# A change to a kernel

A Trainium2 kernel in raw Bass. Each change is traced through the code before it is run; then its result is given, and at the end why.

## The inputs

The reference program's inputs, by name, type and shape:

~~~text
x: float32 [625, 768]
src: int32 [20625]
dst: int32 [20625]
L0_gnn_W: float32 [768, 768]
L0_gnn_b: float32 [768]
L0_mix_W_qkv: float32 [768, 2304]
L0_mix_W_proj: float32 [768, 768]
L0_mix_b_proj: float32 [768]
L0_mix_proj_mat: float32 [266, 64]
L0_ffn_gate_w: float32 [768, 16]
L0_ffn_gate_b: float32 [16]
L0_ffn_fc1_w: float32 [16, 768, 1536]
L0_ffn_fc1_b: float32 [16, 1536]
L0_ffn_ln_w: float32 [16, 1536]
L0_ffn_ln_b: float32 [16, 1536]
L0_ffn_fc2_w: float32 [16, 1536, 768]
L0_ffn_fc2_b: float32 [16, 768]
~~~

## The kernel

This version passes the check below. Parts that the changes do not touch are left out, as marked.

~~~python
import math
from contextlib import ExitStack
import concourse.bass as bass
from concourse import mybir
F32 = mybir.dt.float32
F32R = mybir.dt.float32r
BF16 = mybir.dt.bfloat16
F16 = mybir.dt.float16
I32 = mybir.dt.int32
U32 = mybir.dt.uint32
ALU = mybir.AluOpType
ACT = mybir.ActivationFunctionType
AX = mybir.AxisListType
N, D = 625, 768
TP, NT = 125, 5
C = D // 128
EDGES = 20625
ET = EDGES // TP
BUCKETS = NT * NT
# ... lines 20 to 28 left out
H, HD, M = 12, 64, 266
MAIN = 256
TAIL = M - MAIN
# ... lines 32 to 34 left out
E, F = 16, 1536
FC = F // 128
# ... lines 37 to 40 left out
BLOCKS = NT + (E - 1) + (N * TOPK - (E - 1)) // SLOTS
TW = BLOCKS + 2
ROUND = 12582912.0
EXPERT, LAST_OF, NEW_BEFORE = range(3)
# ... lines 45 to 55 left out
def beside(n, third):
    return ET_TILES * (3 * (n - FIRST_BESIDE) + third) // (3 * (LAST_BESIDE - FIRST_BESIDE))
class Chain:
    def __init__(self, eng, sem, base=0):
        self.eng, self.sem, self.base, self.n = eng, sem, base, 0
    def __call__(self, ins):
        ins.then_inc(self.sem, 1)
        self.n += 1
        self.eng.wait_ge(self.sem, self.base + self.n)
def row(v):
    return v.rearrange("(a n) -> a n", a=1)
def rsqrt(dve, link, y, v, eps, half, tmp):
# ... lines 68 to 70 left out
    for _ in range(3):
        if v.shape[-1] == 1:
            link(dve.scalar_tensor_tensor(out=tmp, in0=y, scalar=half, in1=y, op0=ALU.mult, op1=ALU.mult))
        else:
            link(dve.tensor_tensor(tmp, y, y, ALU.mult))
            link(dve.tensor_tensor(tmp, tmp, half, ALU.mult))
        link(dve.scalar_tensor_tensor(out=y, in0=tmp, scalar=1.5, in1=y, op0=ALU.subtract, op1=ALU.mult))
def gps_kernel(nc, x, src, dst, gnn_w, gnn_b, w_qkv, w_proj, b_proj, proj_mat, gate_w, gate_b,
               fc1_w, fc1_b, ln_w, ln_b, fc2_w, fc2_b, out, xn2_dram, table_dram,
               edge_dram, region_dram, bias1_dram, bias2_dram):
    ctx = ExitStack()
    with ctx:
        base0 = (nc.sbuf_base + 31) // 32 * 32
        def at(name, offset, shape, dt=F32):
            return nc.alloc_sbuf_tensor_at(name, shape, dt, offset=base0 + offset)
        KB6 = F * 4
        w1hi = at("w1hi", 0, [128, C, F], F32R)
        w1lo = at("w1lo", 6 * KB6, [128, C, F], F32R)
        w2hi = at("w2hi", 12 * KB6, [128, FC, D], F32R)
        w2lo = at("w2lo", 18 * KB6, [128, FC, D], F32R)
        w1raw = at("w1raw", 6 * KB6, [128, C, F])
        w2raw = at("w2raw", 18 * KB6, [128, FC, D])
        LOOP = 27 * KB6
        xg = at("xg", LOOP, [128, D])
        xthi = at("xthi", LOOP + 3072, [128, C, 128], F32R)
        xtlo = at("xtlo", LOOP + 6144, [128, C, 128], F32R)
        hid = at("hid", LOOP + 9216, [128, F])
        hthi = at("hthi", LOOP + 15360, [128, FC, 128], F32R)
        htlo = at("htlo", LOOP + 21504, [128, FC, 128], F32R)
        ysb = at("ysb", LOOP + 27648, [128, D])
        endhi = at("endhi", 0, [128, FC, 128], F32R)
        endlo = at("endlo", 6144, [128, FC, 128], F32R)
        SMALL = LOOP + 30720 + 3104
        wraw = {"k": at("wk", 0, [128, C, D]), "v": at("wv", 18432, [128, C, D]),
                "q": at("wq", 150016, [128, C, D]), "h": at("wg", 55296, [128, C, D])}
        wlow = {"k": at("wklo", 0, [128, C, D], F32R), "v": at("wvlo", 18432, [128, C, D], F32R),
                "q": at("wqlo", 150016, [128, C, D], F32R), "h": at("wglo", 55296, [128, C, D], F32R)}
# ... lines 108 to 120 left out
        xn = at("xn", 162560, [TP, NT, D])
        xhi = at("xhi", 88832, [128, C, N + 1], F32R)
        xlo = at("xlo", 73728, [128, C, N + 1], F32R)
        ao = at("ao", 88832, [TP, NT, D])
        hs = at("hs", 89088, [TP, NT, D])
        xn2 = at("xn2", 73728, [TP, NT, D])
# ... lines 127 to 132 left out
        hrow = at("hrow", 168448, [TP, NT, D])
        wp = at("wp", 150016, [128, C, D])
        xs = at("xs", 184320, [TP, NT, D])
# ... lines 136 to 142 left out
        bias2 = at("bias2", 28864, [TP, 2, D], F32)
        iota_n = at("iota_n", 183808, [128, TP], F16)
        sq = at("sq", 193536, [128, 2, N])
        ehot = at("ehot", 104192, [TP, BUCKETS, ET], BF16)
# ... lines 147 to 153 stand in the diff
            size = 2 if dt in (BF16, F16) else 4
            t = at(name, m0, shape, dt)
            m0 += (math.prod(shape[1:]) * size + 31) // 32 * 32
# ... lines 157 to 175 left out
        def rt(name, shape, dt=F32):
            nonlocal r0
            size = 4 if dt != BF16 else 2
            t = at(name, r0, shape, dt)
            r0 += (math.prod(shape[1:]) * size + 31) // 32 * 32
            return t
        cmp1 = rt("cmp1", [TP, NT, E, E], BF16)
        cmp2 = rt("cmp2", [TP, NT, E, E], BF16)
        bcmp = rt("bcmp", [128, TW, E])
        sc = rt("sc", [TP, NT, E])
        pr = rt("pr", [TP, NT, E])
        mx = rt("mx", [TP, NT])
        rank = rt("rank", [TP, NT, E])
        comb = rt("comb", [TP, NT, E])
        member = rt("member", [TP, NT, E], BF16)
        pos = rt("pos", [TP, NT, E])
        quo = rt("quo", [TP, NT, E])
        pick = rt("pick", [TP, 2, NT, E])
        slotf = rt("slotf", [TP, TOPK, NT])
        total = rt("total", [128, NT, E])
        nblk = rt("nblk", [128, E])
        base = rt("base", [128, E])
        btmp = rt("btmp", [128, E, E])
        biota_i = rt("biota_i", [128, TW], I32)
        biota = rt("biota", [128, TW])
        bsum = rt("bsum", [128, TW])
# ... lines 202 to 208 stand in the diff
        s0 = SMALL
        def small(name, shape, dt=F32):
            nonlocal s0
            size = 2 if dt in (BF16, F16) else 4
            t = at(name, s0, shape, dt)
            s0 += (math.prod(shape[1:]) * size + 31) // 32 * 32
            return t
        assert SMALL >= 184320 + NT * D * 4
        ident = small("ident", [128, 128])
        lnwb = small("lnwb", [128, 2, E, FC])
        lnw, lnb = lnwb[:, 0, :, :], lnwb[:, 1, :, :]
        src_i = at("src_i", s0, [TP, 2, ET], I32)
        ef = at("ef", s0 + 1344, [TP, 2, ET])
# ... lines 222 to 228 stand in the diff
        lnmv = at("lnmv", s0 + 1728, [TP, NT, 2])
        lnrs = at("lnrs", s0 + 1792, [TP, 5, NT])
        sel2 = at("sel2", s0 + 3488, [128, WIDE + 10])
        diag = at("diag", s0 + 2496, [TAILS, H])
        dinv = at("dinv", s0 + 2752, [TP, 5, NT])
        kmax = at("kmax", s0 + 2880, [128, 16])
        rden = at("rden", s0 + 2592, [TP, 2, 6])
        prefix = at("prefix", s0 + 2944, [TP, 128], BF16)
        onesb = at("onesb", s0 + 3200, [TP, 128], BF16)
        kmax5 = kmax[0:TP, 4:4 + 2 * NT]
        s0 += 4096
        table = small("table", [128, TW, 2], I32)
        shared = small("shared", [128, NT, 2], I32)
        sharedf = small("sharedf", [128, NT])
        pair = at("pair", s0, [TP, TOPK, NT, 2], I32)
        slot = at("slot", s0 + 160, [TP, TOPK, NT], U32)
        tri = at("tri", s0 + 256, [128, E, E], BF16)
        s0 += 768
        btab = small("btab", [128, 3, TW + 1], I32)
        st6 = small("st6", [128, 3, 6])
        mv = small("mv", [128, 2])
        rs = small("rs", [128, 4])
        gidx = small("gidx", [128, 1], U32)
        sidx = small("sidx", [128, 2], U32)
        xpad = small("xpad", [128, C])
        ones = small("ones", [128, WIDE])
        assert base0 + s0 <= nc.sbuf_usable_end, (base0 + s0, nc.sbuf_usable_end)
        banks = ctx.enter_context(nc.psum_tensor("banks", [128, 8 * 512], F32))
        bank = [banks[:, 512 * b:512 * b + 512] for b in range(8)]
        hid_ps = bank[0:3]
        tr_ps = bank[3:6]
        y_ps = bank[6:8]
# ... lines 261 to 310 left out
        groups([("at",) + k for k in T8], R8)
# ... lines 312 to 322 left out
        groups([("gate", 0)], [5])
# ... lines 324 to 329 left out
        groups([("gate", 1)], [7])
# ... lines 331 to 334 left out
        def fill(pe, key):
# ... lines 336 to 347 left out
        def sems(names):
            return [sem(n) for n in names.split()]
        ld_x = [sem(f"ld_x{i}") for i in range(NT)]
        ld_idx, ld_bias, ld_proj, ld_gate, ld_ln, ld_wp, ld_eb, ld_gb, ld_table, ld_edges, ld_offs, ld_bf = sems(
            "ld_idx ld_bias ld_proj ld_gate ld_ln ld_wp ld_eb ld_gb ld_table ld_edges ld_offs ld_bf")
        st_x1 = [sem(f"st_x1_{i}") for i in range(NT)]
        st_xn2 = [sem(f"st_xn2_{i}") for i in range(NT)]
        st_padrow, st_pad, st_slot, st_epad, st_offs, st_bias = sems(
# ... lines 356 to 368 stand in the diff
        ld_w1 = [sem(f"ld_w1_{u}") for u in range(C)]
        ld_w2 = [sem(f"ld_w2_{u}") for u in range(C)]
        w1_hi, w2_hi, w1_lo, w2_lo, w1_lo_pool, w2_lo_pool, w1_used, w2_used = sems(
            "w1_hi w2_hi w1_lo w2_lo w1_lo_pool w2_lo_pool w1_used w2_used")
        gidx_ok, gathered, x_turned, xthi_ok, xtlo_ok = sems("gidx_ok gathered x_turned xthi_ok xtlo_ok")
        fc1_ok, gelu_ok, ln_own, ln_ok, h_turned, v_scaled, hthi_ok, htlo_ok = sems(
            "fc1_ok gelu_ok ln_own ln_ok h_turned v_scaled hthi_ok htlo_ok")
        fc2_ok, y_ok, sidx_ok, scattered = sems("fc2_ok y_ok sidx_ok scattered")
# ... lines 377 to 382 left out
        def turn_tokens(pe, name, rows, ready):
            for kind, k in T8:
                ps = fill(pe, (name, kind, k))
                if kind == "c":
# ... lines 387 to 392 left out
                filled(last, (name, kind, k))
        def take_turned(act, name, to):
            for kind, k in T8:
                ps = read(act, (name, kind, k))
                if kind == "c":
# ... lines 398 to 402 left out
                emptied(ins, (name, kind, k))
        def all_turned(eng, name):
            for kind, k in T8:
                taken(eng, (name, kind, k))
# ... lines 407 to 414 left out
        def split_low(dve, name, s):
            dve.wait_ge(half_hi, HALVES.index((name, s)) + 1)
            dve.tensor_tensor(wlow[name][:, :, 384 * s:384 * s + 384], wraw[name][:, :, 384 * s:384 * s + 384],
                              high_half(name, s)[:, :, :].bitcast(F32), ALU.subtract).then_inc(half_lo, 1)
# ... lines 419 to 429 left out
        def split_lo(eng, second, e, units):
            mine = eng.engine == mybir.EngineType.Pool
            low = (w2_lo_pool if mine else w2_lo) if second else (w1_lo_pool if mine else w1_lo)
            for u in units:
                if pools(second, u) == mine:
                    eng.wait_ge(w2_hi if second else w1_hi, C * e + u + 1)
                    eng.tensor_tensor(unit(w2lo if second else w1lo, second, u), unit(w2raw if second else w1raw, second, u),
                                      unit(w2hi if second else w1hi, second, u).bitcast(F32), ALU.subtract).then_inc(low, 1)
# ... lines 438 to 444 left out
        def entry(eng, r, j, top):
            return eng.value_load(btab[0:1, r, bass.ds(j, 1)], min_val=0, max_val=top)
        def block_count(eng, r, less):
            return eng.value_load(btab[0:1, r, TW:TW + 1], min_val=NT + E - 1 - less, max_val=BLOCKS - less)
        def with_first(eng, j, do):
            with eng.If(entry(eng, LAST_OF, j, 1)):
                do(eng, False, entry(eng, EXPERT, j + 1, E - 1))
        def with_second(eng, j, do):
            with eng.If(entry(eng, NEW_BEFORE, j, 1)):
                do(eng, True, entry(eng, EXPERT, j - 1, E - 1))
# ... lines 455 to 460 left out
        def _(sp):
# ... lines 462 to 467 left out
            def load_qkv(name, a):
                sp.dma_start(wraw[name][:, :, :], w_qkv.rearrange("(c p) n -> p c n", c=C)[:, :, a:a + D]).then_inc(ld_w[name], 16)
            load_qkv("v", 2 * D)
            load_qkv("k", D)
            sp.wait_ge(epad_ok, 1)
            sp.dma_start(edge_dram.rearrange("(p w) a -> p w a", p=128), epad[:, :, :].bitcast(I32)).then_inc(st_epad, 16)
            sp.dma_start(bias_f[:, 0:F // 8], fc1_b.rearrange("e (j c) -> (e j) c", j=8)).then_inc(ld_bf, 16)
            sp.dma_start(bias_f[:, F // 8:], fc2_b.rearrange("e (j c) -> (e j) c", j=8)).then_inc(ld_bf, 16)
            done(sp, ("xt", "l", 4))
            sp.wait_ge(eslot_ok, 2)
            load_qkv("q", 0)
# ... lines 479 to 486 stand in the diff
                    sp.dma_start(xs[a:b, i, :], x[TP * i + a:TP * i + b, :]).then_inc(ld_x[i], 16)
            sp.dma_start(wp[:, :, :], w_proj.rearrange("(c p) n -> p c n", c=C)).then_inc(ld_wp, 16)
            fc1_units = fc1_w.rearrange("e (c p) n -> e p c n", c=C)
            fc2_units = fc2_w.rearrange("e (c p) n -> e p c n", c=FC)
            def load(second, e, u):
                if second:
                    sp.dma_start(w2raw[:, 2 * u:2 * u + 2, :], fc2_units[bass.ds(e, 1), :, 2 * u:2 * u + 2, :]
                                 .rearrange("a p c n -> (a p) c n")).then_inc(ld_w2[u], 16)
                else:
                    sp.dma_start(w1raw[:, u, :], fc1_units[bass.ds(e, 1), :, u, :]
# ... lines 497 to 500 left out
            sp.dma_start(bias2[:, 0, :], row(gnn_b).broadcast_to([TP, D])).then_inc(ld_bias, 16)
            sp.dma_start(bias2[:, 1, :], row(b_proj).broadcast_to([TP, D])).then_inc(ld_bias, 16)
# ... lines 503 to 505 left out
            for u in range(3):
                load(True, 0, u)
            sp.dma_start(xn2_dram[N:N + 1, :].rearrange("a (p c) -> (a p) c", p=128), xpad[:, :]).then_inc(st_padrow, 16)
# ... lines 509 to 518 stand in the diff
            sp.dma_start(gateb[:, :], row(gate_b).broadcast_to([TP, E])).then_inc(ld_gb, 16)
            sp.wait_ge(route_const, 2)
            sp.dma_start(table_dram.rearrange("(p w) a -> p w a", p=128), padt[:, :, :]).then_inc(st_pad, 16)
            for i in range(NT):
# ... lines 523 to 533 left out
            nb = sp.value_load(btab[0:1, LAST_OF, TW:TW + 1], min_val=NT + E - 1, max_val=BLOCKS)
            def load_first(j):
                with sp.If(entry(sp, LAST_OF, j, 1)):
                    e = entry(sp, EXPERT, j + 1, E - 1)
                    for u in range(C):
                        sp.wait_ge(w1_used, C * j + u + 1)
                        load(False, e, u)
            def load_second(j):
# ... lines 542 to 548 stand in the diff
                load_first(j)
            load_second(nb)
        @block.gpsimd
        def _(pool):
            pool.iota(iota_i[:, :], [[1, TP]], base=0, channel_multiplier=0)
            pool.iota(etile_i[:, :], [[1, 2]], base=0, channel_multiplier=2).then_inc(iota_ok, 1)
# ... lines 555 to 563 left out
            pool.memset(xlo[:, :, N:N + 1].bitcast(F32), 0.0).then_inc(const_ok, 1)
            pool.wait_ge(const_ok, 1)
            pool.affine_select(out=ident[:, :], in_=ident[:, :], compare_op=ALU.not_equal, fill=1.0, base=0,
                               pattern=[[-1, 128]], channel_multiplier=1)
            pool.affine_select(out=prefix[:, :], in_=prefix[:, :], compare_op=ALU.is_ge, fill=0.0, base=-1,
                               pattern=[[1, 128]], channel_multiplier=-1)
            pool.affine_select(out=tri[:, :, :], in_=tri[:, :, :], compare_op=ALU.is_ge, fill=0.0, base=-1,
                               pattern=[[1, E], [-1, E]], channel_multiplier=0)
            pool.affine_select(out=diag[:, :], in_=diag[:, :], compare_op=ALU.is_ge, fill=0.0, base=0,
                               pattern=[[-TAIL, H]], channel_multiplier=1)
            pool.memset(sel2[0:64, 10:11], 0.5).then_inc(const_ok, 1)
            pool.wait_ge(const_ok, 2)
            pool.memset(sel2[64:128, 11:12], 0.5).then_inc(const_ok, 1)
            pool.wait_ge(const_ok, 3)
            pool.affine_select(out=diag[:, :], in_=diag[:, :], compare_op=ALU.is_ge, fill=0.0, base=TAIL - 1,
                               pattern=[[TAIL, H]], channel_multiplier=-1).then_inc(const_ok, 1)
            pool.wait_ge(const_ok, 4)
            pool.wait_ge(st_epad, 16)
            for k in range(ET):
                for n, (a, b) in enumerate(HALVES_OF_EDGES):
                    if k == a:
                        pool.wait_ge(eslot_ok, n + 1)
                if k >= IN_FLIGHT:
                    pool.wait_ge(st_edges[k % IN_FLIGHT], 16 * (k // IN_FLIGHT))
                pool.indirect_dma_start(out=edge_dram, out_offset=bass.IndirectOffsetOnAxis(ap=eslot[:, k:k + 1], axis=0),
# ... lines 589 to 595 stand in the diff
            pool.tensor_copy(sharedf[:, :], shared[:, :, 0]).then_inc(shared_rows, 1)
            pool.wait_ge(shared_rows, 3)
            pool.affine_select(out=sharedf[:, :], in_=sharedf[:, :], compare_op=ALU.is_ge, fill=float(N), base=TP - 1,
                               pattern=[[0, NT]], channel_multiplier=-1).then_inc(shared_rows, 1)
            pool.wait_ge(shared_rows, 4)
            pool.tensor_copy(shared[:, :, 0], sharedf[:, :]).then_inc(shared_rows, 1)
            done(pool, ("pj", NT - 1, 1))
            pool.memset(gatew[:, C * E:], 0.0).then_inc(gate_pad, 1)
            pool.wait_ge(h_scaled, NT)
# ... lines 605 to 613 stand in the diff
            pool.iota(pair[:, :, :, 0], [[0, TOPK], [TP, NT]], base=0, channel_multiplier=1).then_inc(route_const, 2)
            pool.memset(xg[:, :], 0.0).then_inc(xt_zero, 1)
            pool.wait_ge(shared_rows, 5)
# ... lines 617 to 623 left out
            pool.sem_inc(gidx_ok, NT - 1)
            def gather(b):
                pool.tensor_copy(gidx[:, 0:1], table[:, bass.ds(b, 1), 0]).then_inc(gidx_ok, 1)
                pool.wait_ge(gidx_ok, b)
                pool.sem_inc(passed, 1)
                pool.indirect_dma_start(out=xg[:, :], out_offset=None, in_=xn2_dram,
                                        in_offset=bass.IndirectOffsetOnAxis(ap=gidx[:, 0:1], axis=0)).then_inc(gathered, 16)
# ... lines 631 to 633 left out
            def take_slots(j):
                pool.tensor_copy(sidx[:, :], table[:, bass.ds(j - 1, 1), :].rearrange("p w a -> p (w a)")).then_inc(sidx_ok, 1)
            def scatter(j):
                pool.wait_ge(sidx_ok, j)
                pool.wait_ge(y_ok, j + 1)
                pool.sem_inc(passed, 1)
                pool.indirect_dma_start(out=out, out_offset=bass.IndirectOffsetOnAxis(ap=sidx[:, 0:1], axis=0),
# ... lines 641 to 643 left out
            def low_beside_gelu(j):
                def do(eng, second, e):
                    eng.wait_ge(fc1_ok, 3 * j + 1)
# ... lines 647 to 662 left out
            for k in range(TOPK):
                for i in range(NT):
                    pool.indirect_dma_start(
                        out=table_dram, out_offset=bass.IndirectOffsetOnAxis(ap=slot[:, k, i:i + 1], axis=0),
# ... lines 667 to 673 left out
            gather_after(3)
            scatter(3)
            take_shared(4)
# ... lines 677 to 693 stand in the diff
            pool.wait_ge(gathered, 16 * end)
        @block.vector
        def _(dve):
            link = Chain(dve, dve_own)
            def norm(rows, to, p, own):
                width = rows.shape[-1]
                step = 512 if width % 512 == 0 else 384
                parts = width // step
# ... lines 702 to 704 left out
                dve.sem_inc(passed, 1)
                own(dve.bn_aggr(mv[0:p, :], st6[0:p, 0:parts, :]))
                rsqrt(dve, own, rs[0:p, 3:4], mv[0:p, 1:2], LN_EPS, rs[0:p, 1:2], rs[0:p, 2:3])
                return dve.tensor_scalar(to, rows, mv[0:p, 0:1], rs[0:p, 3:4], ALU.subtract, ALU.mult)
# ... lines 709 to 714 left out
            link(dve.tensor_scalar(eq[:, :, :], eq[:, :, :], ROUND, ROUND, ALU.add, ALU.subtract))
# ... lines 716 to 722 left out
            def run(a, b):
                hot = ehot[:, a:b, :].rearrange("p b k -> p (b k)")
                return dve.tensor_tensor_scan(erun[:, a:b, :].rearrange("p b k -> p (b k)"),
                                              ones[0:TP, 0:1].broadcast_to([TP, (b - a) * ET]), hot,
                                              0.0 if a == 0 else erun[:, a - 1, ET - 1:ET], ALU.mult, ALU.add)
            def bucket_totals():
                link(dve.tensor_copy(elast[:, :], erun[:, :, ET - 1]))
                dve.tensor_copy(etot[:, 0:1], elast[:, 0:1])
                dve.tensor_tensor(etot[:, 1:BUCKETS], elast[:, 1:BUCKETS], elast[:, 0:BUCKETS - 1], ALU.subtract).then_inc(etot_ok, 1)
            def edge_slots():
                ps = read(dve, ("er", 0))
                link(dve.tensor_scalar(etiles[:, :], ps[:, 32:32 + BUCKETS], 1.0 / 128, 127.0 / 128 - 0.5 + 0.5 / 128, ALU.mult, ALU.add))
                link(dve.tensor_scalar(etiles[:, :], etiles[:, :], ROUND, ROUND, ALU.add, ALU.subtract))
                link(dve.tensor_tensor_scan(eend[:, :], ones[:, 0:BUCKETS], etiles[:, :], 0.0, ALU.mult, ALU.add))
                link(dve.tensor_tensor(efrom[:, :], eend[:, :], etiles[:, :], ALU.subtract))
# ... lines 738 to 740 left out
                link(dve.tensor_tensor(efrom[0:TP, 1:BUCKETS], efrom[0:TP, 1:BUCKETS], elast[:, 0:BUCKETS - 1], ALU.subtract))
            def slots_of(a, b):
# ... lines 743 to 749 left out
                link(dve.tensor_scalar(base_of, base_of, ROUND, ROUND, ALU.add, ALU.subtract))
                link(dve.scalar_tensor_tensor(out=value, in0=base_of, scalar=-EDGE_RANGE, in1=value, op0=ALU.mult, op1=ALU.add))
                link(dve.tensor_scalar(quo_of, value, 1.0 / 128, -0.5 - 0.5 / 128, ALU.mult, ALU.add))
                link(dve.tensor_scalar(quo_of, quo_of, ROUND, ROUND, ALU.add, ALU.subtract))
# ... lines 754 to 757 left out
            def tile_regions():
                link(dve.tensor_tensor(etcmp[:, :, :], eend[:, :].unsqueeze(1).broadcast_to([128, 2, BUCKETS]),
                                       etile[:, :].unsqueeze(2).broadcast_to([128, 2, BUCKETS]), ALU.is_le))
# ... lines 761 to 764 left out
                link(dve.tensor_scalar(quarter, quarter, ROUND, ROUND, ALU.add, ALU.subtract))
                link(dve.tensor_scalar(quarter, quarter, 512.0 - 4 * TP, None, ALU.mult))
                link(dve.scalar_tensor_tensor(out=at_column, in0=region, scalar=float(TP), in1=quarter, op0=ALU.mult, op1=ALU.add))
                dve.tensor_copy(eoffs[:, :], at_column).then_inc(eoffs_ok, 1)
# ... lines 769 to 778 stand in the diff
                dve.tensor_tensor(oh[:, n % RING, :, :, :], iota_r[:, :, :].unsqueeze(1).broadcast_to([128, BATCH, TP, 2]),
                                  ecode[:, BATCH * n:BATCH * n + BATCH, :].unsqueeze(2).broadcast_to([128, BATCH, TP, 2]),
                                  ALU.is_equal).then_inc(oh_ready, 1)
# ... lines 782 to 786 left out
            def x_lower(kind, k):
                dve.wait_ge(xhi_ok, T8.index((kind, k)) + 1)
                ps = bank[plan[("xt", kind, k)][0]]
                if kind == "c":
                    ins = dve.tensor_tensor(xlo[:, k, 0:4 * TP], ps[:, 0:4 * TP], xhi[:, k, 0:4 * TP].bitcast(F32), ALU.subtract)
                else:
                    n = min(C, k + 4) - k
                    ins = dve.tensor_tensor(xlo[:, k:k + n, 4 * TP:N], ps[:, 0:n * TP].rearrange("p (c t) -> p c t", t=TP),
                                            xhi[:, k:k + n, 4 * TP:N].bitcast(F32), ALU.subtract)
                emptied(ins, ("xt", kind, k))
# ... lines 797 to 799 left out
            dve.sem_inc(passed, 1)
# ... lines 801 to 809 left out
            dve.wait_ge(const_ok, 1)
            link(run(0, 8))
            for kind, k in T8[:C]:
                x_lower(kind, k)
            split_low(dve, "h", 0)
            for kind, k in T8[C:]:
                x_lower(kind, k)
# ... lines 817 to 830 left out
            def square(name, o):
# ... lines 832 to 836 left out
                elif n >= 2:
                    dve.wait_ge(sq_used, n - 1 if n <= C else n - 2)
                of = kt if name == "k" else qt
                dve.tensor_tensor(sq[:, n % 2, :], of[:, o, :], of[:, o, :], ALU.mult).then_inc(sq_ok, 1)
# ... lines 841 to 858 left out
            dve.tensor_scalar(nbias[:, 2, :], nbias[:, 0, :], -1.0, kmax[0:TP, 1:2], ALU.mult, ALU.subtract).then_inc(kbias_ok, 1)
# ... lines 860 to 870 left out
            def q_bias(i, p):
# ... lines 872 to 876 left out
                dve.tensor_tensor(nbias[:, 3, n:n + 2], nbias[:, 3, n:n + 2], nbias[:, 1, n:n + 2],
                                  ALU.subtract).then_inc(qbias_ok, 1)
            def q_features(i, g):
# ... lines 880 to 884 left out
                dve.tensor_scalar(q1tail[:, i % 2, heads, :], q1[i % 2][:, heads, MAIN:M], FEAT_EPS, ratio,
                                  ALU.add, ALU.mult).then_inc(q1_ok, 1)
            squares_to(("sqq", 0), 1)
            taken(dve, ("sqq", 0))
            for g in range(2):
                ps = read(dve, ("kvt", g))
                dve.wait_ge(const_ok, 4)
# ... lines 892 to 917 left out
            dve.tensor_copy(iota_r[:, :, :], iota_n[:, :].unsqueeze(2).broadcast_to([128, TP, 2])).then_inc(iota_r_ok, 1)
# ... lines 919 to 952 left out
            for n in range(1, COUNT_BANKS, 2):
                width = min(4, BUCKETS - 4 * n) * TP
                dve.tensor_copy(adj[:, 4 * TP * n:4 * TP * n + width], bank[n][0:TP, 0:width]).then_inc(adj_ok, 1)
# ... lines 956 to 975 left out
            def x1_and_norm(i):
# ... lines 977 to 982 left out
                dve.sem_inc(x1_ok, 1)
                norm(xs[:, i, :], xn2[:, i, :], TP, link).then_inc(xn2_ok, 1)
            def x_low_shared():
                dve.wait_ge(xthi_ok, 1)
                dve.wait_ge(xt_zero, 1)
                dve.tensor_tensor(xtlo[:, :, 0:TP], xn2t[:, 0, :, :], xthi[:, :, 0:TP].bitcast(F32), ALU.subtract).then_inc(xtlo_ok, 1)
            def x_low(b):
# ... lines 990 to 992 left out
                dve.tensor_tensor(xtlo[:, 4:6, :].rearrange("p c t -> p (c t)"), tr_ps[1][:, 0:256],
                                  xthi[:, 4:6, :].rearrange("p c t -> p (c t)").bitcast(F32), ALU.subtract).then_inc(xtlo_ok, 1)
            STEPS = 11
            def hidden_low(j, hi=hthi, lo=htlo):
                dve.wait_ge(hthi_ok, j)
                dve.tensor_tensor(lo[:, :, :].rearrange("p c t -> p (c t)"), hid[:, :],
                                  hi[:, :, :].rearrange("p c t -> p (c t)").bitcast(F32), ALU.subtract).then_inc(htlo_ok, 1)
# ... lines 1000 to 1007 left out
            def scores():
# ... lines 1009 to 1012 left out
                dve.tensor_tensor(sc[:, :, :], sc[:, :, :], mx[:, :].unsqueeze(2).broadcast_to([TP, NT, E]),
                                  ALU.subtract).then_inc(sc_ok, 1)
# ... lines 1015 to 1043 left out
            def slots():
# ... lines 1045 to 1056 left out
                dve.wait_ge(route_const, 2)
# ... lines 1058 to 1076 left out
                dve.tensor_tensor(btab[:, LAST_OF, TW:TW + 1], base[:, E - 1:E], nblk[:, E - 1:E], ALU.add).then_inc(btab_ok, 1)
# ... lines 1078 to 1109 left out
            nb = dve.value_load(btab[0:1, LAST_OF, TW:TW + 1], min_val=NT + E - 1, max_val=BLOCKS)
            end = block_count(dve, EXPERT, 1)
# ... lines 1112 to 1125 left out
        def _(act):
# ... lines 1127 to 1131 left out
            for n, of in enumerate((ln_w, ln_b)):
                act.dma_start(lnrow[:, 2 * n:2 * n + 2, :],
                              of.rearrange("(t e) (c p) -> (e c) t p", t=2, c=FC)).then_inc(ld_ln, 16)
            ps = read(act, ("pt", 0))
            emptied(act.activation(projt[:, :], ps[:, 0:M], ACT.Copy), ("pt", 0))
            act.wait_ge(const_ok, 1)
            act.activation(xhi[:, :, N], xpad[:, :], ACT.Copy)
            act.wait_ge(norm_ok, 1)
            for i in (0, 2, 4):
                act.wait_ge(ld_x[i], 32)
                act.activation(xn[:, i, :], xs[:, i, :], ACT.Identity, scale=lnrs[:, 3, i:i + 1],
                               bias=lnrs[:, 4, i:i + 1]).then_inc(xn_ok, 1)
# ... lines 1144 to 1194 left out
            act.wait_ge(st_bias, 32)
# ... lines 1196 to 1209 left out
            def q_exp(i, p):
                for h in (2 * p, 2 * p + 1):
                    n = H * i + h
                    ps = read(act, ("ddq", i, h))
                    act.wait_ge(qbias_ok, H // 2 * i + p + 1)
                    emptied(act.activation(q1[i % 2][:, h, :], ps[0:TP, 0:M], ACT.Exp, bias=nbias[:, 3, n:n + 1]), ("ddq", i, h))
            def take_pair(i, p):
                ps = read(act, ("q1t", i, p))
                n = H // 2 * i + p
                if n >= 2:
                    act.wait_ge(q1t_used, n - 1)
# ... lines 1221 to 1248 left out
            for n in range(0, COUNT_BANKS, 2):
                width = min(4, BUCKETS - 4 * n) * TP
                act.activation(adj[:, 4 * TP * n:4 * TP * n + width], bank[n][0:TP, 0:width], ACT.Copy).then_inc(adj_ok, 1)
# ... lines 1252 to 1275 left out
            def gelu(j):
                for n in range(3):
                    act.wait_ge(fc1_ok, 3 * j + n + 1)
                    act.activation(hid[:, 512 * n:512 * n + 512], hid_ps[n][:, :], ACT.Gelu).then_inc(gelu_ok, 1)
# ... lines 1280 to 1283 left out
            def weigh(j):
                act.wait_ge(fc2_ok, j)
                act.wait_ge(sidx_ok, j)
                act.activation(ysb[:, 0:384], y_ps[0][:, 0:384], ACT.Copy, scale=sidx[:, 1:2].bitcast(F32))
                act.activation(ysb[:, 384:768], y_ps[1][:, 0:384], ACT.Copy, scale=sidx[:, 1:2].bitcast(F32)).then_inc(y_ok, 1)
            act.sem_inc(y_ok, 1)
# ... lines 1290 to 1325 left out
            nb = act.value_load(btab[0:1, LAST_OF, TW:TW + 1], min_val=NT + E - 1, max_val=BLOCKS)
            end = block_count(act, EXPERT, 1)
# ... lines 1328 to 1341 left out
            act.wait_ge(htlo_ok, end)
# ... lines 1343 to 1351 left out
        def _(pe):
            pe.wait_ge(const_ok, 3)
# ... lines 1354 to 1367 left out
            def half_square(name, o, i):
                key, n = (("sqk", 0), o) if name == "k" else (("sqq", 0), C + o)
                first, last_one = o == 0 and i == 0, o == C - 1 and i == NT - 1
# ... lines 1371 to 1400 left out
            def columns_times(name, o, squares=None):
                half, place = o // 3, 128 * (o % 3)
                if place == 0:
                    wait_half(pe, name, half)
# ... lines 1405 to 1465 left out
            def attend(i, p):
# ... lines 1467 to 1474 left out
                last.then_inc(q1t_used, 1)
# ... lines 1476 to 1482 left out
            for i in range(NT):
                pe.wait_ge(q1_ok, 2 * i + 1)
                turn_pair(i, 0)
                for p in range(H // 2):
                    if p == 2:
                        pe.wait_ge(q1_ok, 2 * i + 2)
# ... lines 1489 to 1501 left out
            pe.wait_ge(const_ok, 3)
# ... lines 1503 to 1505 left out
            def counts_begin():
# ... lines 1507 to 1509 left out
                for n in range(COUNT_BANKS):
                    width = min(4, BUCKETS - 4 * n) * TP
# ... lines 1512 to 1516 left out
            def count(a, b):
                for t in range(a, b):
# ... lines 1519 to 1524 left out
                    last = pe.matmul(banks[0:TP, bass.ds(where[t % OFFSETS], TP)], made[:, :, 0], made[:, :, 1],
# ... lines 1526 to 1532 left out
            def project_out(n):
# ... lines 1534 to 1536 left out
                ps = fill(pe, ("pj", i, s))
                for c in range(C):
# ... lines 1539 to 1542 left out
                    if FIRST_BESIDE <= n < LAST_BESIDE and c % 2:
                        count(beside(n, c // 2), beside(n, c // 2 + 1))
# ... lines 1545 to 1547 left out
            ps = fill(pe, ("deg", 0))
# ... lines 1549 to 1553 left out
            def messages(i):
                for s in range(2):
                    ps = fill(pe, ("gnn", i, s))
# ... lines 1557 to 1561 left out
            def turn_xn2(i):
                for s, n in ((0, 4), (1, 2)):
                    ps = fill(pe, ("x2", i, s))
                    pe.wait_ge(xn2_ok, i + 1)
                    for c in range(n):
                        last = pe.transpose(ps[:, c * TP:c * TP + TP], xn2[:, i, 128 * (4 * s + c):128 * (4 * s + c) + 128], ident[0:TP, 0:TP])
                    filled(last, ("x2", i, s))
            def gate(i):
                g, place = (0, i) if i < GATES_TOGETHER else (1, i - GATES_TOGETHER)
                ps = fill(pe, ("gate", g)) if place == 0 else bank[plan[("gate", g)][0]]
                for s in range(2):
                    taken(pe, ("x2", i, s))
                for c in range(C):
                    last = pe.matmul(ps[0:TP, GATE * place:GATE * place + GATE], xn2t[:, i % 2, c, :], gatew[:, E * c:E * c + GATE],
                                     start=c == 0, stop=c == C - 1)
                if i in (GATES_TOGETHER - 1, NT - 1):
                    filled(last, ("gate", g))
# ... lines 1579 to 1581 left out
            turn_xn2(0)
            pe.wait_ge(ld_gate, 16)
            pe.wait_ge(gate_pad, 1)
            gate(0)
            turn_xn2(1)
            messages(3)
            gate(1)
            turn_xn2(2)
# ... lines 1590 to 1592 left out
                    last = pe.transpose(tr_ps[c // 4][:, 128 * (c % 4):128 * (c % 4) + 128], xg[:, 128 * c:128 * c + 128], ident[:, :])
                last.then_inc(x_turned, 1)
            def turn_h(j):
                pe.wait_ge(ln_ok, j)
# ... lines 1597 to 1606 stand in the diff
                        beside[c]()
                    wait_split(pe, False, e, c)
                    for k, (a, w) in enumerate(((xthi, w1hi), (xthi, w1lo), (xtlo, w1hi))):
                        for n in range(3):
# ... lines 1611 to 1618 stand in the diff
                    if c in beside:
                        beside[c]()
                    if c % 2 == 0:
                        wait_split(pe, True, e, c // 2)
# ... lines 1623 to 1634 stand in the diff
                ps = fill(pe, ("cnt", 0))
                filled(pe.matmul(ps[:, 0:NT * E], onesb[:, :], member[:, :, :].rearrange("p i e -> p (i e)"),
                                 start=True, stop=True), ("cnt", 0))
                ps = fill(pe, ("pos", 0))
                filled(pe.matmul(ps[0:TP, 0:NT * E], prefix[:, 0:TP], member[:, :, :].rearrange("p i e -> p (i e)"),
# ... lines 1640 to 1659 stand in the diff
            taken(pe, ("gate", 1))
            leave(1, 0)
            turn_and_enter(2, 0)
# ... lines 1663 to 1665 left out
            leave(2, 0)
            turn_and_enter(3, 0)
            leave(3, 0)
            pe.wait_ge(btab_ok, 1)
            nb = pe.value_load(btab[0:1, LAST_OF, TW:TW + 1], min_val=NT + E - 1, max_val=BLOCKS)
            end = block_count(pe, EXPERT, 1)
# ... lines 1672 to 1686 stand in the diff
        "L0_ffn_ln_b", "L0_ffn_fc2_w", "L0_ffn_fc2_b"]
def kernel(**inputs):
    import numpy as np
# ... lines 1690 to 1693 left out
    for name in _INS:
        a = np.ascontiguousarray(inputs[name])
        arrays[f"in_{name}"] = a
        args.append(nc.dram_tensor(f"in_{name}", a.shape, mybir.dt.from_np(a.dtype), kind="ExternalInput").ap())
    out = nc.dram_tensor("out", (N, D), F32, kind="ExternalOutput").ap()
    xn2_dram = nc.dram_tensor("xn2_dram", (N + 1, D), F32, kind="Internal").ap()
# ... lines 1700 to 1707 stand in the diff
~~~

## The check

Each version is built for the chip and then run in the instruction-level simulator with its race detector on. The run must end, and the outputs must be finite and agree with the reference within bounds. A version can fail by a data race, a semaphore race, a deadlock, NaN or inf, wrong values, a read of memory that it has not written, or a refusal by the build. The simulator fills memory that was never written with NaN and refuses most reads of bytes that still belong to an earlier tile.

## Change 1, to the kernel above

~~~diff
--- before.py
+++ after.py
@@ -147,7 +147,7 @@
         erun = at("erun", 150016, [TP, BUCKETS, ET], BF16)
         epos = at("epos", 36864, [TP, BUCKETS, ET])
         bias_f = at("bias_f", 53376, [128, (F + D) // 8])
-        bias_s = at("bias_s", 36864, [128, 3, (F + D) // 8], BF16)
+        bias_s = at("bias_s", 36864, [128, 2, (F + D) // 8], F32R)
         m0 = 112448
         def mid(name, shape, dt=F32):
             nonlocal m0
@@ -202,7 +202,8 @@
         gateb = rt("gateb", [TP, E])
         gatew = rt("gatew", [128, C * E + GATE - E])
         padt = rt("padt", [128, TW, 2], I32)
-        selw = rt("selw", [128, E], BF16)
+        selw = rt("selw", [128, E])
+        sel_now = rt("sel_now", [128, 2], F32R)
         assert r0 <= LOOP, r0 - LOOP
         prow = at("prow", 177920, [MC, 3, 2 * HD])
         lnrow = at("lnrow", 177920 + 1536, [LR, 4, 128])
@@ -222,7 +223,8 @@
         eq = at("eq", s0 + 2688, [TP, 2, ET])
         epair = at("epair", s0, [TP, ET, 2])
         eslot = at("eslot", s0 + 1344, [TP, ET], U32)
-        bsplit = small("bsplit", [128, F + D], BF16)
+        bsplit = small("bsplit", [128, 512 + 384], F32R)
+        s0 += 1024
         projt = at("projt", s0, [128, M])
         nbias = at("nbias", s0 + 1472, [TP, 4, 60])
         lnst = at("lnst", s0 + 1472, [TP, NT, 2, 6])
@@ -356,13 +358,13 @@
             "st_padrow st_pad st_slot st_epad st_offs st_bias")
         st_edges = [sem(f"st_edges{n}") for n in range(IN_FLIGHT)]
         ld_w = {name: sem(f"ld_w_{name}") for name in "hvkq"}
-        const_ok, route_const, sel_ok, dve_own, passed = sems("const_ok route_const sel_ok dve_own passed")
+        const_ok, route_const, sel_ok, sel_ready, biased, dve_own, passed = sems("const_ok route_const sel_ok sel_ready biased dve_own passed")
         iota_ok, norm_ok, xn_ok, xn_dve, xhi_ok, x_biased, h_scaled = sems("iota_ok norm_ok xn_ok xn_dve xhi_ok x_biased h_scaled")
         iota_r_ok, epad_ok, etot_ok, eslot_ok, eoffs_ok, bias_ok, eye_ok, oh_ready, oh_free, counted, adj_ok, adjsum_ok = sems(
             "iota_r_ok epad_ok etot_ok eslot_ok eoffs_ok bias_ok eye_ok oh_ready oh_free counted adj_ok adjsum_ok")
         half_hi, half_lo, vones_ok, sq_ok, sq_used, kmax_ok, kbias_ok, kexp_ok, k1_ok = sems(
             "half_hi half_lo vones_ok sq_ok sq_used kmax_ok kbias_ok kexp_ok k1_ok")
-        qbias_ok, q1_ok, q1t_used, bsplit_zero = sems("qbias_ok q1_ok q1t_used bsplit_zero")
+        qbias_ok, q1_ok, q1t_used = sems("qbias_ok q1_ok q1t_used")
         gate_pad, shared_rows, shared_ok, xt_zero = sems("gate_pad shared_rows shared_ok xt_zero")
         x1_ok, xn2_ok, sc_ok, ex_ok, member_ok, slots_ok, btab_ok = sems(
             "x1_ok xn2_ok sc_ok ex_ok member_ok slots_ok btab_ok")
@@ -479,8 +481,8 @@
             sp.wait_ge(eoffs_ok, 1)
             sp.dma_start(region_dram.rearrange("(p w) -> p w", p=128), eoffs[:, :]).then_inc(st_offs, 16)
             sp.wait_ge(bias_ok, 1)
-            sp.dma_start(bias1_dram.rearrange("g e (j c) -> (e j) g c", j=8), bias_s[:, :, 0:F // 8]).then_inc(st_bias, 16)
-            sp.dma_start(bias2_dram.rearrange("g e (j c) -> (e j) g c", j=8), bias_s[:, :, F // 8:]).then_inc(st_bias, 16)
+            sp.dma_start(bias1_dram.rearrange("g e (j c) -> (e j) g c", j=8), bias_s[:, :, 0:F // 8].bitcast(F32)).then_inc(st_bias, 16)
+            sp.dma_start(bias2_dram.rearrange("g e (j c) -> (e j) g c", j=8), bias_s[:, :, F // 8:].bitcast(F32)).then_inc(st_bias, 16)
             done(sp, ("sqq", 0))
             for i in range(NT):
                 for a, b in ((0, 112), (112, TP)):
@@ -509,10 +511,14 @@
             edges_stored(sp)
             sp.dma_start(etab[:, :, :].bitcast(I32), edge_dram.rearrange("(p w) a -> p w a", p=128)).then_inc(ld_edges, 16)
             sp.wait_ge(st_bias, 32)
-            sp.wait_ge(bsplit_zero, 1)
-            for g in range(3):
-                sp.dma_start(bsplit[32 * g:32 * g + E, 0:F], bias1_dram[g, :, :]).then_inc(ld_eb, 16)
-                sp.dma_start(bsplit[32 * g:32 * g + E, F:F + D], bias2_dram[g, :, :]).then_inc(ld_eb, 16)
+            def bias_rows(group, column, of):
+                for half in range(2):
+                    a = 32 * group + E * half
+                    sp.dma_start(bsplit[a:a + E, column:column + of.shape[-1]].bitcast(F32), of[half, :, :]).then_inc(ld_eb, 16)
+            for group in range(3):
+                bias_rows(group, 0, bias1_dram[:, :, 512 * group:512 * group + 512])
+            bias_rows(3, 0, bias2_dram[:, :, 0:384])
+            bias_rows(0, 512, bias2_dram[:, :, 384:D])
             done(sp, ("pj", NT - 1, 1))
             sp.dma_start(gatew[:, 0:C * E].rearrange("p (c n) -> p c n", c=C),
                          gate_w.rearrange("(c p) n -> p c n", c=C)).then_inc(ld_gate, 16)
@@ -542,7 +548,10 @@
                 with sp.If(entry(sp, NEW_BEFORE, j, 1)):
                     e = entry(sp, EXPERT, j - 1, E - 1)
                     for u in range(C):
-                        sp.wait_ge(w2_used, C * j + u + 1)
+                        if u < C - 1:
+                            sp.wait_ge(w2_used, (C - 1) * j + u + 1)
+                        else:
+                            sp.wait_ge(y_ok, j)
                         load(True, e, u)
             with sp.Fori(FIXED, nb) as j:
                 load_second(j)
@@ -589,7 +598,6 @@
                                         in_=epair[:, k, :].bitcast(I32), in_offset=None).then_inc(st_edges[k % IN_FLIGHT], 16)
             split_lo(pool, False, 0, range(C))
             edges_stored(pool)
-            pool.memset(bsplit[:, :], 0.0).then_inc(bsplit_zero, 1)
             pool.iota(shared[:, :, 0], [[TP, NT]], base=0, channel_multiplier=1).then_inc(shared_rows, 1)
             pool.memset(shared[:, :, 1], 0).then_inc(shared_rows, 1)
             pool.wait_ge(shared_rows, 2)
@@ -605,9 +613,20 @@
             pool.memset(xthi[:, :, TP:128].bitcast(F32), 0.0)
             pool.memset(xtlo[:, :, TP:128].bitcast(F32), 0.0).then_inc(xt_zero, 1)
             pool.memset(selw[:, :], 0.0).then_inc(sel_ok, 1)
-            for g in range(3):
+            for g in range(128 // E):
                 pool.wait_ge(sel_ok, g + 1)
-                pool.affine_select(out=selw[:, :], in_=selw[:, :], compare_op=ALU.not_equal, fill=1.0, base=-32 * g, pattern=[[-1, E]], channel_multiplier=1).then_inc(sel_ok, 1)
+                pool.affine_select(out=selw[:, :], in_=selw[:, :], compare_op=ALU.not_equal, fill=1.0, base=-E * g,
+                                   pattern=[[-1, E]], channel_multiplier=1).then_inc(sel_ok, 1)
+            pool.wait_ge(sel_ok, 1 + 128 // E)
+            pool.sem_inc(sel_ready, 6)
+            def select(n, e):
+                pool.tensor_copy(sel_now[:, n:n + 1], selw[:, bass.ds(e, 1)]).then_inc(sel_ready, 1)
+            def select_after(j, e, e_next):
+                pool.wait_ge(biased, j + 1)
+                select(0, e_next)
+                select(1, e)
+            select(0, 0)
+            select(1, 0)
             pool.iota(biota_i[:, :], [[1, TW]], base=0, channel_multiplier=0)
             pool.iota(padt[:, :, 0], [[0, TW]], base=N, channel_multiplier=0)
             pool.memset(padt[:, :, 1], 0)
@@ -677,17 +696,20 @@
             pool.wait_ge(btab_ok, 1)
             nb = pool.value_load(btab[0:1, LAST_OF, TW:TW + 1], min_val=NT + E - 1, max_val=BLOCKS)
             low_beside_gelu(NT - 1)(pool, False, 1)
+            select_after(NT - 1, 0, 1)
             gather_after(NT - 1)
             scatter(NT - 1)
             take_shared(NT)
             end, rest = block_count(pool, EXPERT, 1), block_count(pool, NEW_BEFORE, 2)
             with pool.Fori(NT, rest) as j:
                 with_first(pool, j, low_beside_gelu(j))
+                select_after(j, entry(pool, EXPERT, j, E - 1), entry(pool, EXPERT, j + 1, E - 1))
                 gather_after(j)
                 scatter(j)
                 take_slots(j + 1)
             with pool.Fori(rest, nb) as j:
                 with_first(pool, j, low_beside_gelu(j))
+                select_after(j, entry(pool, EXPERT, j, E - 1), entry(pool, EXPERT, j + 1, E - 1))
                 scatter(j)
                 take_slots(j + 1)
             scatter(nb)
@@ -769,10 +791,7 @@
             def split_biases():
                 dve.wait_ge(ld_bf, 32)
                 link(dve.tensor_copy(bias_s[:, 0, :], bias_f[:, :]))
-                link(dve.tensor_tensor(bias_f[:, :], bias_f[:, :], bias_s[:, 0, :], ALU.subtract))
-                link(dve.tensor_copy(bias_s[:, 1, :], bias_f[:, :]))
-                link(dve.tensor_tensor(bias_f[:, :], bias_f[:, :], bias_s[:, 1, :], ALU.subtract))
-                dve.tensor_copy(bias_s[:, 2, :], bias_f[:, :]).then_inc(bias_ok, 1)
+                dve.tensor_tensor(bias_s[:, 1, :], bias_f[:, :], bias_s[:, 0, :].bitcast(F32), ALU.subtract).then_inc(bias_ok, 1)
             def one_hots(n):
                 if n >= RING:
                     dve.wait_ge(oh_free, n - RING + 1)
@@ -1597,10 +1616,19 @@
                 for c in range(FC):
                     last = pe.transpose(tr_ps[c // 4][:, 128 * (c % 4):128 * (c % 4) + 128], hid[:, 128 * c:128 * c + 128], ident[:, :])
                 last.then_inc(h_turned, 1)
-            def bias(ps, e, a, b):
-                return pe.matmul(ps, selw[:, bass.ds(e, 1)].broadcast_to([128, 128]), bsplit[:, a:b],
-                                 start=False, stop=True)
-            def fc1(j, e, beside={}):
+            def bias(ps, n, group, column, first):
+                width = ps.shape[-1]
+                a = 32 * group
+                return pe.matmul(ps, sel_now[a:a + 32, n:n + 1].broadcast_to([32, 128]), bsplit[a:a + 32, column:column + width],
+                                 start=first, stop=not first)
+            def hidden_bias():
+                for n in range(3):
+                    last = bias(hid_ps[n][:, :], 0, n, 0, False)
+                    last.then_inc(fc1_ok, 1)
+            def out_bias():
+                bias(y_ps[0][:, 0:384], 1, 3, 0, True)
+                return bias(y_ps[1][:, 0:384], 1, 0, 512, True)
+            def fc1(j, e, beside={}, with_out=False):
                 pe.wait_ge(xtlo_ok, j + 1)
                 for c in range(C):
                     if c in beside:
@@ -1611,8 +1639,10 @@
                             last = pe.matmul(hid_ps[n][:, :], a[:, c, :], w[:, c, 512 * n:512 * n + 512],
                                              start=c == 0 and k == 0, stop=False)
                     last.then_inc(w1_used, 1)
-                for n in range(3):
-                    bias(hid_ps[n][:, :], e, 512 * n, 512 * n + 512).then_inc(fc1_ok, 1)
+                hidden_bias()
+                if with_out:
+                    pe.wait_ge(y_ok, j)
+                    out_bias().then_inc(biased, 1)
             def fc2(j, e, high=hthi, low=htlo, beside={}):
                 pe.wait_ge(htlo_ok, j)
                 for c in range(FC):
@@ -1623,12 +1653,12 @@
                     for k, (a, w) in enumerate(((high, w2hi), (high, w2lo), (low, w2hi))):
                         for s in range(2):
                             last = pe.matmul(y_ps[s][:, 0:384], a[:, c, :], w[:, c, 384 * s:384 * s + 384],
-                                             start=c == 0 and k == 0, stop=False)
-                    if c % 2:
+                                             start=False, stop=c == FC - 1 and k == 2)
+                    if c == FC - 1:
+                        last.then_inc(fc2_ok, 1)
+                    elif c % 2:
                         last.then_inc(w2_used, 1)
-                bias(y_ps[0][:, 0:384], e, F, F + 384)
-                bias(y_ps[1][:, 0:384], e, F + 384, F + D).then_inc(fc2_ok, 1)
-            pe.sem_inc(w2_used, 2 * C)
+            pe.sem_inc(w2_used, 2 * (C - 1))
             def places():
                 pe.wait_ge(member_ok, 1)
                 pe.wait_ge(y_ok, 2)
@@ -1640,20 +1670,23 @@
                                  start=True, stop=True), ("pos", 0))
             for s in range(2):
                 taken(pe, ("gnn", 2, s))
-            pe.wait_ge(sel_ok, 4)
-            pe.wait_ge(ld_eb, 96)
+            pe.wait_ge(sel_ready, 8)
+            pe.wait_ge(ld_eb, 160)
             fc1(0, 0, {2: lambda: gate(2), 4: lambda: turn_xn2(3)})
+            pe.sem_inc(biased, 1)
             gate(3)
             turn_x(1)
             messages(4)
-            def turn_and_enter(j, e, beside={}):
+            def turn_and_enter(j, e, beside={}, with_out=False):
                 pe.wait_ge(xtlo_ok, j + 1)
                 turn_h(j)
-                fc1(j, e, beside)
-            def leave(j, e_before):
+                fc1(j, e, beside, with_out)
+            def leave(j, e_before, with_out=False):
                 pe.wait_ge(v_scaled, j)
                 turn_x(j + 1)
-                pe.wait_ge(y_ok, j)
+                if not with_out:
+                    pe.wait_ge(y_ok, j)
+                    out_bias().then_inc(biased, 1)
                 fc2(j, e_before)
             taken(pe, ("gate", 0))
             turn_and_enter(1, 0, {3: lambda: turn_xn2(4), 5: lambda: gate(4)})
@@ -1672,15 +1705,18 @@
             with pe.Fori(FIXED, end) as j:
                 e_before = entry(pe, EXPERT, j - 1, E - 1)
                 e = entry(pe, EXPERT, j, E - 1)
-                turn_and_enter(j, e)
-                leave(j, e_before)
+                pe.wait_ge(sel_ready, 2 * j)
+                turn_and_enter(j, e, with_out=True)
+                leave(j, e_before, with_out=True)
             def turn_last():
                 pe.wait_ge(v_scaled, end)
                 turn_h(nb)
-            turn_and_enter(end, E - 1)
-            pe.wait_ge(y_ok, end)
+            pe.wait_ge(sel_ready, 2 * end)
+            turn_and_enter(end, E - 1, with_out=True)
             fc2(end, entry(pe, EXPERT, end - 1, E - 1), beside={END_TURN_AT: turn_last})
             pe.wait_ge(y_ok, nb)
+            pe.wait_ge(sel_ready, 2 * nb)
+            out_bias()
             fc2(nb, E - 1, endhi, endlo)
 _INS = ["x", "src", "dst", "L0_gnn_W", "L0_gnn_b", "L0_mix_W_qkv", "L0_mix_W_proj", "L0_mix_b_proj",
         "L0_mix_proj_mat", "L0_ffn_gate_w", "L0_ffn_gate_b", "L0_ffn_fc1_w", "L0_ffn_fc1_b", "L0_ffn_ln_w",
@@ -1700,8 +1736,8 @@
     table_dram = nc.dram_tensor("table_dram", (128 * TW, 2), I32, kind="Internal").ap()
     edge_dram = nc.dram_tensor("edge_dram", (128 * ET_TILES, 2), I32, kind="Internal").ap()
     region_dram = nc.dram_tensor("region_dram", (256,), I32, kind="Internal").ap()
-    bias1_dram = nc.dram_tensor("bias1_dram", (3, E, F), BF16, kind="Internal").ap()
-    bias2_dram = nc.dram_tensor("bias2_dram", (3, E, D), BF16, kind="Internal").ap()
+    bias1_dram = nc.dram_tensor("bias1_dram", (2, E, F), F32, kind="Internal").ap()
+    bias2_dram = nc.dram_tensor("bias2_dram", (2, E, D), F32, kind="Internal").ap()
     gps_kernel(nc, *args, out, xn2_dram, table_dram, edge_dram, region_dram, bias1_dram, bias2_dram)
     r = run_bass_kernel_spmd(nc, [arrays], core_ids=[0])
     return r.results[0]["out"]
~~~

### Trace

1. Hunks in order.
- `bias_s`: BF16 x3 becomes F32R x2 at 36864.
- `selw` becomes F32; new `sel_now` [128, 2] F32R.
- `bsplit`: [128, 2304] BF16 becomes [128, 896] F32R, plus `s0 += 1024`.
- Semaphores `sel_ready` and `biased` come, `bsplit_zero` goes.
- SP: bias stores bitcast; ten `bsplit` loads on `ld_eb`; `load_second` waits on `w2_used` with C-1 and on `y_ok`.
- Pool: memset of `bsplit` gone; eight selects into `selw`; `select` and `select_after`.
- DVE: two-way split.
- PE: K=32 bias matmuls by row group, out bias opening the `y_ps` banks 6 and 7, `fc2` with `start=False`, new waits.
- DRAM: `bias1_dram` and `bias2_dram` become (2, E, .) F32.

2. Space. Old `bsplit` is 2304*2 = 4608 bytes; the new one is 896*4 = 3584, and 1024 more gives 4608. Every later `small` offset is unchanged. `bias_s` is 2*288*4 = 2304 bytes, 36864 to 39168, below `bias_f` at 53376. `selw` grows 32 bytes and `sel_now` takes 32 under `assert r0 <= LOOP`. The start of `r0` and `GATE` are left out, so that total cannot be formed; growth is 64 bytes.

3. With the memset gone, is every `bsplit` byte that is read written first? `bias_rows` writes `a = 32*group + 16*half`, 16 rows each. Groups 0, 1 and 2 fill rows 0-95, columns 0:512. Group 3 fills rows 96-127, columns 0:384. The last call fills rows 0-31, columns 512:896. The matmuls read exactly those: `bias(hid_ps[n], 0, n, 0, False)`, then group 3 at column 0 and group 0 at column 512, width 384. No unwritten row is read. There are 5*2 = 10 DMAs, so 160, and `pe.wait_ge(ld_eb, 160)` is the full count.

4. The memset also ordered `bsplit` after its aliases `src_i`, `epair`, `eslot`, `ef` and `eq`. Do the SP loads still follow them? SP runs `edges_stored(sp)` itself just before, and earlier `sp.wait_ge(eslot_ok, 2)`. The scatters that read `epair` and `eslot` are complete if `edges_stored` does for SP what it did for Pool; its body is left out, but the same helper stood before the memset. The DVE uses precede `eslot_ok`. No removed wait is left behind: `bsplit_zero` had one waiter, now gone.

5. Split. `bias_s[:, 0, :]` is written as F32R under `link`; the subtract then reads it bitcast to F32 and increments `bias_ok`. SP stores both parts after `bias_ok`, bits unchanged, and the reload waits `st_bias` 32. The matmul gets F32R data that was rounded when written. Expert e has its high part at row e and its low part at 16+e of each group.

6. `selw`: base `-E*g` for g = 0..7 sets 1.0 where p - 16g - e = 0, so row p selects expert p mod 16. In each 32-row group that gives high plus low. The waits are `g + 1`, then 9; the memset and eight selects give 9. `sel_now` is written from it by Pool `tensor_copy`, F32 to F32R in SBUF, same partitions, hence same core.

7. Operands. The lhsT is `sel_now[a:a+32, n:n+1].broadcast_to([32, 128])` and the rhs `bsplit[a:a+32, ...]`; both start at 0, 32, 64 or 96, starts the Trainium skill allows for row tiles (TensorE: Matmul & The Clock Gate). The old selector was also a step-0 stationary, though BF16; for F32R the Trainium skill does not say. This stays a residual risk.

8. Row tiles into one bank? The Trainium skill (PSUM — Partial Sum Buffer) warns that different row tiles of one tiling mode may collide in a bank. Bank 0 gets group 0, bank 1 group 1, bank 2 group 2, bank 6 group 3, bank 7 group 0. No bank sees two of the bias matmuls' small row tiles; the full matmuls are another mode.

9. Accumulation. `out_bias` has start=True on each y bank, clears the bits and writes 384 columns on 128 partitions; `fc2` adds with start=False and stops at c = 11, k = 2. In `fc1` the first full matmul starts and the bias adds last. Each y bank has one group, so no bit is cleared midway. `fc1_ok` still rises three times per block.

10. `out_bias` no longer has `fc2`'s `htlo_ok` wait ahead of it. Could it overwrite a bank still being read? For j = 1, `taken(pe, ("gate", 1))` stands before `leave(1, 0)`, which covers gate bank 7. `y_ok` j means `weigh(j-1)` has finished, counting ACT's initial 1. For "cnt" and "pos" before `leave(2, 0)` the banks and the three lines there are left out; not decided here.

11. `biased` and `sel_ready`. `biased`: 1 after `fc1(0)`, then 2, 3, 4 from leaves 1-3; iteration 4 (taking FIXED as 4, left out) gives 5. `select_after(4, 0, 1)` waits 5, then raises `sel_ready` from 8 to 10. PE iteration 4 waits 8, iteration 5 waits 10 and gets hidden expert 1, out expert 0: right. In general `select_after(j)` ends at 2(j+1). At the end, PE at `end` = nb-1 makes `biased` nb; Pool at j = nb-1 waits nb and raises `sel_ready` to 2nb; PE's last wait is 2nb. Every threshold needs all earlier increments, each from one engine. PE's reads are over before Pool rewrites, since `biased` sits on the last bias matmul.

12. A cycle? Pool's `select_after(j)` needs `out_bias(j)`, which needs `weigh(j-1)`, hence `fc2(j-1)` and `sidx_ok` j-1, already taken in an earlier Pool iteration. `turn_x(j+1)` comes after `out_bias(j)` on PE, so the gather behind the select is not needed by it. The moved `y_ok` wait would hang only if ACT placed `weigh(j-1)` after work on `x_turned` of block j+1. The ACT loop is left out, but Pool's `scatter(j)` in its iteration j waits `y_ok` j+1, which suggests `weigh(j)` in iteration j.

13. `w2_used`. Per `fc2`: c = 1, 3, 5, 7, 9 give 5 = C-1; the initial is 10. After `fc2(j-1)` it is 5(j+1); `load_second(j)` waits at most 5j+5. Unit 5 waits `y_ok` j, hence `fc2_ok` j-1, on the last matmul. All reads of unit 5 are over.

14. `entry(pool, EXPERT, j + 1, E - 1)` at j = nb-1 reads column nb, at most BLOCKS = TW-2, so inside `btab`. Is it at most 15? The computing lines are left out. SP's `load_first(nb-1)` already tests LAST_OF there and must find 0, consistent with the count staying at 15. The value selected into column 0 is never used.

15. Weighing. Every printed count and order agrees. The riskiest new access is Pool's rewrite of `sel_now` under PE's reads, closed by `pool.wait_ge(biased, j + 1)`. Left over are the F32R broadcast operand, hidden ACT order and hidden banks. The forecast is a pass.

Verdict before the run: it passes the check (chance of passing: 77 in 100).

### Result

The version passed the check. It also gave the right result on a Trainium2 chip.

## Why change 1 passed

A near version failed with a data race:

~~~text
PsumBankConflict: PSUM bank conflict (core 0): DVE READ(banks) and the earlier PE WRITE(banks) both use PSUM bank 7, partitions 0-31, and nothing orders them: the earlier instruction is PE instruction #1929 and engine DVE is only synchronized with PE instructions through #1915.
Prior Instruction I-8824 :  PE Matmult out=[dt.float32@banks_set+3584:[[4096, 128], [1, 384]]] in=[dt.float32r@bsplit_168_set+512:[[896, 32], [1, 384]], dt.float32r@sel_now_158_set+128:[[256, 32], [1, 128]]] start_tensor_calc=True stop_tensor_calc=False tile_size=(32, 128) tile_position=(0, 0)  update:S[biased]++1
[cut]
~~~

From that version to this one (the hunks that bear on the fault; 5 others are left out):

~~~diff
--- before.py
+++ after.py
@@ -1626,5 +1629,5 @@
                 bias(y_ps[0][:, 0:384], 1, 3, 0, True)
                 return bias(y_ps[1][:, 0:384], 1, 0, 512, True)
-            def fc1(j, e, beside={}, enters=True):
+            def fc1(j, e, beside={}, with_out=False):
                 pe.wait_ge(xtlo_ok, j + 1)
                 for c in range(C):
@@ -1637,11 +1640,8 @@
                                              start=c == 0 and k == 0, stop=False)
                     last.then_inc(w1_used, 1)
-                if enters:
+                hidden_bias()
+                if with_out:
                     pe.wait_ge(y_ok, j)
-                hidden_bias()
-                if enters:
                     out_bias().then_inc(biased, 1)
-                else:
-                    pe.sem_inc(biased, 1)
             def fc2(j, e, high=hthi, low=htlo, beside={}):
                 pe.wait_ge(htlo_ok, j)
@@ -1673,15 +1673,19 @@
             pe.wait_ge(sel_ready, 8)
             pe.wait_ge(ld_eb, 160)
-            fc1(0, 0, {2: lambda: gate(2), 4: lambda: turn_xn2(3)}, enters=False)
+            fc1(0, 0, {2: lambda: gate(2), 4: lambda: turn_xn2(3)})
+            pe.sem_inc(biased, 1)
             gate(3)
             turn_x(1)
             messages(4)
-            def turn_and_enter(j, e, beside={}):
+            def turn_and_enter(j, e, beside={}, with_out=False):
                 pe.wait_ge(xtlo_ok, j + 1)
                 turn_h(j)
-                fc1(j, e, beside)
-            def leave(j, e_before):
+                fc1(j, e, beside, with_out)
+            def leave(j, e_before, with_out=False):
                 pe.wait_ge(v_scaled, j)
                 turn_x(j + 1)
+                if not with_out:
+                    pe.wait_ge(y_ok, j)
+                    out_bias().then_inc(biased, 1)
                 fc2(j, e_before)
             taken(pe, ("gate", 0))
@@ -1703,11 +1707,11 @@
                 e = entry(pe, EXPERT, j, E - 1)
                 pe.wait_ge(sel_ready, 2 * j)
-                turn_and_enter(j, e)
-                leave(j, e_before)
+                turn_and_enter(j, e, with_out=True)
+                leave(j, e_before, with_out=True)
             def turn_last():
                 pe.wait_ge(v_scaled, end)
                 turn_h(nb)
             pe.wait_ge(sel_ready, 2 * end)
-            turn_and_enter(end, E - 1)
+            turn_and_enter(end, E - 1, with_out=True)
             fc2(end, entry(pe, EXPERT, end - 1, E - 1), beside={END_TURN_AT: turn_last})
             pe.wait_ge(y_ok, nb)
~~~

The place most easily broken is PSUM bank 7 in the prologue. `groups([("gate", 1)], [7])` puts the second gate group in that bank, and `y_ps = bank[6:8]` also makes it half of the output. `out_bias` now opens both output banks ahead of `fc2`.

In the near version every `fc1` with `enters` issued `out_bias`. `turn_and_enter(1, 0, {3: lambda: turn_xn2(4), 5: lambda: gate(4)})` therefore ran `gate(4)` and then the bias write inside one `fc1`. Its only guard there, `pe.wait_ge(y_ok, j)` with j = 1, is already met by ACT's initial `act.sem_inc(y_ok, 1)`.

The message names a PE matmul at offset 3584 = 7 * 512, reading `bsplit` and `sel_now` and updating `biased`: the second half of `out_bias`. It conflicts with a DVE read of bank 7. The DVE instruction is cut, so that it takes the gate scores, and that the block is j = 1, is likely.

In this version the first blocks keep `with_out=False`, and `leave` issues the bias. `taken(pe, ("gate", 1))` stands before `leave(1, 0)`. Only the steady loop and the last entry pass `with_out=True`.

The rule is in the message and on the PSUM page: two engines must not touch one bank and quadrant unordered. In the kernel before the change, `fc2` wrote these banks only after that `taken`.

The trace in hindsight. The forecast was right. Step 10 decided it: it asked whether the early `out_bias` could overwrite a bank still being read, and closed that for bank 7 with `taken(pe, ("gate", 1))`. Step 15 ranked the `sel_now` rewrite as riskiest, while the near run shows bank 7 was the place that broke.

Recounted and holding: `ld_eb` 160, `sel_ready` 8 then 10, `biased` 5 at block 4, `w2_used` 10 + 5(j-1) = 5(j+1).

The result settles step 7's F32R broadcast stationary, on simulator and chip. For the inputs run it also closes the doubts resting on left-out lines: the `r0` total in 2, `FIXED` in 11, ACT's order in 12, the "cnt" and "pos" banks in 10, `edges_stored` in 4, the `btab` entries in 14.

To carry over. When a change moves the first write of a PSUM bank earlier, list every other group planned into that bank, and check in the prologue as well as the loop that the writer waits for that group's reader; a semaphore with an initial increment may already be met on the first trip.
